# A change to a kernel

A Trainium2 kernel in Tile. Each change is traced through the code before it is run; then its result is given, and at the end why.

## The inputs

From the reference program:

~~~python
kernel_name = 'mk_gnn_preln_d2_gnn_r8_2dc41a'
~~~

The reference program's inputs, by name, type and shape:

~~~text
x: float32 [12500, 128]
src: int32 [400000]
dst: int32 [400000]
edge_attr_42: float32 [400000, 42]
edge_weight: float32 [400000]
node_vec: float32 [12500]
L0_gnn_w_rel1: float32 [10, 128, 128]
L0_gnn_root1: float32 [128, 128]
L0_gnn_b1: float32 [128]
L0_gnn_w_rel2: float32 [10, 128, 128]
L0_gnn_root2: float32 [128, 128]
L0_gnn_b2: float32 [128]
L1_gnn_W_l: float32 [128, 128]
L1_gnn_W_r: float32 [128, 128]
L1_gnn_att: float32 [4, 32]
L1_gnn_bias: float32 [128]
~~~

## The kernel

This version passes the check below. Parts that the changes do not touch are left out, as marked.

~~~python
from contextlib import ExitStack
import concourse.bass as bass
import concourse.tile as tile
from concourse import mybir
from concourse.bass import ds
from concourse.masks import make_identity
from concourse._compat import with_exitstack
F32 = mybir.dt.float32
I32 = mybir.dt.int32
BF16 = mybir.dt.bfloat16
AF = mybir.ActivationFunctionType
OP = mybir.AluOpType
AX = mybir.AxisListType
DRAM = bass.MemoryType.DRAM
PSUM = bass.MemoryType.PSUM
P = 128
J = 25
U = 5
LOW = -1.0e30
# ... lines 20 to 39 left out
):
    nc = tc.nc
    N, D = x.shape
# ... lines 43 to 46 left out
    H, C = att.shape
    assert D == P and H * C == P and N >= P
    G = E // (P * J)
# ... lines 50 to 52 left out
    NP = N + P
    LB = 512
    LM = -(-(G * NW + U) // LB) * LB
    JC = 4
    CHUNKS = [(j, min(JC, J - j)) for j in range(0, J, JC)]
    JH = (J + 1) // 2
    HALVES = [(0, JH), (JH, J - JH)]
    RO = D + 2 * H
    consts = ctx.enter_context(tc.tile_pool(name="consts", bufs=1))
    dram = ctx.enter_context(tc.tile_pool(name="dram", bufs=1, space=DRAM))
# ... lines 63 to 65 left out
    ident = consts.tile([P, P], F32, name="ident")
# ... lines 67 to 70 left out
    pcol = consts.tile([P, 1], F32, name="pcol")
    nc.gpsimd.iota(pcol, pattern=[[0, 1]], base=0, channel_multiplier=1,
                   allow_small_or_imprecise_dtypes=True)
# ... lines 74 to 88 left out
    def normed(pool, xt):
        st = pool.tile([P, nc.vector.BN_STATS_DIM], F32, name="st")
# ... lines 91 to 93 left out
        sd = pool.tile([P, 1], F32, name="sd")
# ... lines 95 to 108 left out
    def transform(load, w_rel, root, b, table, acc, residual):
        with tc.tile_pool(name="tw", bufs=1) as wp, tc.tile_pool(name="tx", bufs=3) as xp, \
                tc.tile_pool(name="tp", bufs=2, space=PSUM) as psum:
# ... lines 112 to 118 left out
            for r in starts:
                hT = load(xp, psum, r)
                ts = xp.tile([P, (R + 1) * D], F32, name="ts")
# ... lines 122 to 147 left out
    edges = ctx.enter_context(tc.tile_pool(name="edges", bufs=1))
    src_i = edges.tile([P, G, J], I32, name="src_i")
    dst_f = edges.tile([P, G, J], F32, name="dst_f")
# ... lines 151 to 156 left out
    def analyse():
        with tc.tile_pool(name="an", bufs=1) as ap, tc.tile_pool(name="anp", bufs=1, space=PSUM) as pp:
# ... lines 159 to 197 left out
            br = ap.tile([1, G + 1], F32, name="br")
# ... lines 199 to 212 left out
            for k, (j0, n) in enumerate(HALVES):
                ch = ap.tile([P, G], F32, name=f"ch{k}")
                nc.vector.tensor_reduce(ch, wide[:, :, j0:j0 + n - 1], AX.X, OP.add)
                nc.vector.tensor_reduce(bad[:, 6 + k:7 + k], ch, AX.X, OP.max)
            nc.vector.tensor_scalar(bad[:, 6:8], bad[:, 6:8], 1.5, None, op0=OP.is_gt)
            worst = ap.tile([P, 1], F32, name="worst")
            nc.vector.tensor_reduce(worst, bad, AX.X, OP.max)
# ... lines 220 to 223 left out
            nc.tensor.matmul(pb[:, 0, :], ones[0:1, :], br[:, :G], start=True, stop=True)
# ... lines 225 to 227 left out
    def first_table():
        with tc.tile_pool(name="vw", bufs=1) as wp, tc.tile_pool(name="vx", bufs=3) as xp, \
                tc.tile_pool(name="vp", bufs=2, space=PSUM) as psum:
# ... lines 231 to 235 left out
            nc.sync.dma_start(b1c, b1.rearrange("(d o) -> d o", o=1))
            nc.sync.dma_start(accT_d[:, NP - P:], zero[:, :P])
            tv = t1_d.rearrange("(n r) d -> n (r d)", r=R)
            for r in starts:
                hT = load_x(xp, psum, r)
                ts = xp.tile([P, R * D], F32, name="ts")
                for k, c in enumerate(range(0, R * D, 512)):
                    n = min(512, R * D - c)
                    ps = psum.tile([P, 512], F32, name="ps")
                    nc.tensor.matmul(ps[:, :n], hT, wall[:, c:c + n], start=True, stop=True)
                    if k % 2:
                        nc.scalar.copy(ts[:, c:c + n], ps[:, :n])
                    else:
                        nc.vector.tensor_copy(ts[:, c:c + n], ps[:, :n])
                pa = psum.tile([P, P], F32, name="pa")
                nc.tensor.matmul(pa, wall[:, R * D:], hT, start=True, stop=True)
                at = xp.tile([P, P], F32, name="at")
                nc.scalar.activation(at, pa, AF.Identity, bias=b1c)
                nc.scalar.dma_start(tv[r:r + P, :], ts)
# ... lines 255 to 260 stand in the diff
            t2_d = sd.tile([NP * R, D], F32, name="t2_d")
# ... lines 262 to 270 stand in the diff
            iotab = sk.tile([P, P], BF16, name="iotab")
            nc.vector.tensor_copy(iotab, iota)
            ecol = sk.tile([P, G], F32, name="ecol")
            nc.vector.tensor_scalar(ecol, eb, pcol, None, op0=OP.is_equal)
            prr = sk.tile([P, G], F32, name="prr")
            nc.vector.tensor_sub(prr, prl, bb)
            nxr = sk.tile([P, G], F32, name="nxr")
# ... lines 278 to 289 stand in the diff
                    th = sq.tile([P, G], F32, name="th")
                    nc.vector.tensor_tensor(th, dst_f[:, :, 0], other, op=OP.is_equal)
                    nc.vector.tensor_mul(th, th, one)
                    pt = sqp.tile([P, P], F32, name="pt")
                    nc.tensor.transpose(pt[:G, :], th, ident)
                    pa = sq.tile([P, P], F32, name="pa")
                    nc.vector.tensor_copy(pa[:G, :], pt[:G, :])
                    nc.scalar.dma_start(pas_d[:, k, :], pa[:G, :])
                    pr = sq.tile([P, P], F32, name="pr")
                    nc.vector.tensor_scalar(pr[:G, :], pt[:G, :], -LOW, LOW, op0=OP.mult, op1=OP.add)
                    nc.scalar.dma_start(pen_d[:, k, :], pr[:G, :])
            def rows_tile(pool, name):
                t = pool.tile([P, D + 1], F32, name=name)
                return t[:, :D], t.bitcast(I32)[0:1, D:]
            def base(cell, g):
                nc.sync.dma_start(cell, dst[g * P * J:g * P * J + 1].rearrange("(o e) -> o e", o=1))
                return nc.sync.value_load(cell, min_val=0, max_val=N - P if g < G - 1 else N)
            def gather(pool, table, ids, n):
                xs = pool.tile([P, J, n], F32, name="xs")
                for j in range(J):
                    nc.gpsimd.indirect_dma_start(
# ... lines 311 to 324 stand in the diff
                def gather_halves(pool, table, ids):
                    xs = []
                    for j0, n in HALVES:
                        x = pool.tile([P, JH, D], F32, name="xs")
                        for j in range(n):
                            nc.gpsimd.indirect_dma_start(
                                out=x[:, j, :], out_offset=None, in_=table,
                                in_offset=bass.IndirectOffsetOnAxis(ap=ids[:, j0 + j:j0 + j + 1], axis=0))
                        xs.append(x)
                    return xs
                def by_slot(pool, g, k):
                    j0, n = HALVES[k]
                    wk = pool.tile([P, 2, JH], F32, name="wk")
                    for c, op in enumerate((OP.is_equal, OP.not_equal)):
                        nc.vector.scalar_tensor_tensor(wk[:, c, :n], dst_f[:, g, j0:j0 + n], dst_f[:, g, j0:j0 + 1],
                                                       w[:, g, j0:j0 + n], op0=op, op1=OP.mult)
                    return wk
                def half_sums(yp, rp, wk, xs, k):
                    n = HALVES[k][1]
                    y = yp.tile([P, 2, JH, D], F32, name="y")
                    nc.vector.tensor_mul(y[:, :, :n, :], xs[:, None, :n, :].to_broadcast([P, 2, n, D]),
                                         wk[:, :, :n, None].to_broadcast([P, 2, n, D]))
                    r = rp.tile([P, 2, D], F32, name="r")
                    nc.vector.tensor_reduce(r, y[:, :, :n, :].rearrange("p c j d -> p c d j"), AX.X, OP.add)
                    return r
                def products(yp, wk, xs, k):
                    n = HALVES[k][1]
                    y = yp.tile([P, 2, D, JH], F32, name="y")
                    for j in range(n):
                        for c in range(2):
                            nc.scalar.activation(y[:, c, :, j], xs[:, j, :], AF.Copy, scale=wk[:, c, j:j + 1])
                    return y
                def product_sums(rp, y, k):
                    n = HALVES[k][1]
                    r = rp.tile([P, 2, D], F32, name="r")
                    nc.vector.tensor_reduce(r, y[:, :, :, :n], AX.X, OP.add)
                    return r
                def one_hots(sp, g):
                    s = sp.tile([P, 4, P], F32, name="s")
# ... lines 364 to 368 left out
                def sums(ps, s, rs, rows):
                    for k in range(2):
                        for c in range(2):
                            a, b = s[:, 2 * k + c, :], rs[k][:, c, :]
                            if not rows:
                                a, b = b, a
                            nc.tensor.matmul(ps, a, b, start=(k == 0 and c == 0), stop=(k == 1 and c == 1),
                                             skip_group_check=True)
                def layer1():
                    with tc.tile_pool(name="fk", bufs=1) as kp, tc.tile_pool(name="fx", bufs=6) as xp, \
                            tc.tile_pool(name="fm", bufs=2) as mp, tc.tile_pool(name="fw", bufs=2) as wp, \
                            tc.tile_pool(name="fs", bufs=2) as sp, tc.tile_pool(name="fy", bufs=2) as yp, \
                            tc.tile_pool(name="fc", bufs=5) as cp, tc.tile_pool(name="fr", bufs=6) as rp, \
                            tc.tile_pool(name="fp", bufs=1, space=PSUM) as p1, \
                            tc.tile_pool(name="fp2", bufs=2, space=PSUM) as p2, \
                            tc.tile_pool(name="fp3", bufs=2, space=PSUM) as p3:
# ... lines 385 to 406 left out
                        def prepare(g, m, ke):
                            z = m[:, :, A0:A0 + R]
                            mx = wp.tile([P, J], F32, name="mx")
                            nc.vector.tensor_reduce(mx, z, AX.X, OP.max)
                            lt = wp.tile([P, J, R], F32, name="lt")
                            nc.vector.tensor_tensor(lt, z, mx[:, :, None].to_broadcast([P, J, R]), op=OP.not_equal)
                            nc.vector.scalar_tensor_tensor(lt, lt, float(R), iotar, op0=OP.mult, op1=OP.add)
                            rel = wp.tile([P, J], F32, name="rel")
                            nc.vector.tensor_reduce(rel, lt, AX.X, OP.min)
                            nc.vector.scalar_tensor_tensor(idx[:, g, :], src_i[:, g, :], float(R), rel,
                                                           op0=OP.mult, op1=OP.add)
                            rh = rp.tile([P, R, J], F32, name="rh")
                            nc.vector.tensor_tensor(rh, iota[:, :R, None].to_broadcast([P, R, J]),
                                                    rel[:, None, :].to_broadcast([P, R, J]), op=OP.is_equal)
                            rm = rp.tile([P, R, J], F32, name="rm")
                            nc.scalar.copy(rm, rh)
                            u = wp.tile([P, R, J], F32, name="u")
                            d = wp.tile([P, R, J], F32, name="d")
                            scan_up(u, ke, rh)
                            scan_down(d, ke, rh, OP.add)
                            pr = p1.tile([R, 2, P], F32, name="pr")
                            nc.tensor.transpose(pr[:, 0, :], u[:, :, J - 1], ident)
                            nc.tensor.transpose(pr[:, 1, :], d[:, :, 0], ident)
                            ro = cp.tile([R, 2, P], F32, name="ro")
                            nc.scalar.copy(ro, pr)
                            return rh, rm, ke, ro
                        def flat(t):
                            return t.rearrange("p r j -> p (r j)")
                        def scan_up(out, keep, data):
                            nc.vector.tensor_tensor_scan(flat(out), keep[:, :R * J], flat(data), 0.0,
                                                         op0=OP.mult, op1=OP.add)
                        def scan_down(out, keep, data, op):
                            nc.vector.tensor_tensor_scan(flat(out)[:, ::-1], keep[:, R * J:0:-1], flat(data)[:, ::-1],
                                                         0.0, op0=OP.mult, op1=op)
# ... lines 441 to 444 left out
                        def inflow(g, rs, ps, before):
                            tr = wp.tile([R, P + 1], F32, name="tr")
                            if g:
                                nc.scalar.copy(tr[:, 0:1], before[:, P:])
                            else:
                                nc.vector.memset(tr[:, 0:1], 0.0)
                            nc.vector.tensor_tensor_scan(tr[:, 1:], ps[g][:, 0, :], rs[g][3][:, 0, :], tr[:, 0:1],
                                                         op0=OP.mult, op1=OP.add)
                            br = wp.tile([R, P + 8], F32, name="br")
                            if g < G - 1:
                                nc.vector.tensor_tensor_scan(br[:, P + 7:P - 1:-1], ps[g + 1][:, 1, 7::-1],
                                                             rs[g + 1][3][:, 1, 7::-1], 0.0, op0=OP.mult, op1=OP.add)
                            else:
                                nc.vector.memset(br[:, P:P + 1], 0.0)
                            nc.vector.tensor_tensor_scan(br[:, P - 1::-1], ps[g][:, 1, ::-1], rs[g][3][:, 1, ::-1],
                                                         br[:, P:P + 1], op0=OP.mult, op1=OP.add)
                            pc = p1.tile([P, 2, R], F32, name="pc")
                            nc.tensor.transpose(pc[:, 0, :], tr[:, :P], ident[:R, :R])
                            nc.tensor.transpose(pc[:, 1, :], br[:, 1:P + 1], ident[:R, :R])
                            io = cp.tile([P, 2, R], F32, name="io")
                            nc.scalar.copy(io, pc)
                            return io, tr
# ... lines 467 to 480 left out
                            at = cp.tile([P, P + 1], F32, name="at")
# ... lines 482 to 501 left out
                        def table(g, hT, xb, b):
                            ts = wp.tile([P, (R + 1) * D], F32, name="ts")
# ... lines 504 to 513 left out
                        ms, rs, ps, ios, xs, pss, nodes, hTs = {}, {}, {}, {}, {}, {}, {}, {}
# ... lines 515 to 517 left out
                        with tc.manual_schedule():
                            for t in range(-4, G + 3):
# ... lines 520 to 550 left out
                                if 0 <= q < G:
# ... lines 552 to 554 left out
                                    xs.pop(q)
                def layer2():
                    with tc.tile_pool(name="hk", bufs=1) as kp, tc.tile_pool(name="hx", bufs=6) as xp, \
                            tc.tile_pool(name="hs", bufs=2) as sp, tc.tile_pool(name="hy", bufs=2) as yp, \
                            tc.tile_pool(name="hc", bufs=4) as cp, \
                            tc.tile_pool(name="hp", bufs=2, space=PSUM) as p2:
                        bob = bcast_row(kp, bias, "bob")
                        wlr = kp.tile([P, XW + D], F32, name="wlr")
                        nc.sync.dma_start(wlr[:, :D], w_l)
                        nc.sync.dma_start(wlr[:, XW:], w_r)
                        attk = kp.tile([P, H], F32, name="attk")
# ... lines 566 to 570 left out
                        pt = p2.tile([P, P], F32, name="ptr")
                        nc.tensor.transpose(pt, wlr[:, :D], ident)
                        wT = kp.tile([P, P], F32, name="wT")
                        nc.vector.tensor_copy(wT, pt)
                        pa = p2.tile([P, 512], F32, name="pt")
                        nc.tensor.matmul(pa[:, :H], wT, attk, start=True, stop=True)
                        nc.vector.tensor_copy(wlr[:, D:XW], pa[:, :H])
                        def load_node(g):
                            ac, cell = rows_tile(cp, "ac")
                            b = base(cell, g)
                            nc.sync.dma_start(ac, acc2_d[g])
                            return ac, b
                        def node(g, sm, ac):
                            x2 = cp.tile([P, D], F32, name="x2")
                            nc.vector.tensor_add(x2, sm, ac)
                            hn = normed(cp, x2)
                            x2b = cp.tile([P, D], F32, name="x2b")
                            nc.vector.tensor_add(x2b, x2, bob)
                            nc.sync.dma_start(x2_d[g], x2b)
                            return hn
                        def table(g, hT, b):
                            pt = p2.tile([P, 512], F32, name="pt")
                            nc.tensor.matmul(pt[:, :XW + D], hT, wlr, start=True, stop=True)
# ... lines 594 to 608 stand in the diff
                                if t < G:
                                    xs[t] = gather_halves(xp, t2_d[:N * R, :], idx[:, t, :])
                                q = t - 2
                                if 0 <= q < G:
                                    nodes[q] = load_node(q)
                                    sms[q] = cp.tile([P, D], F32, name="sm")
                                    nc.scalar.copy(sms[q], pss.pop(q))
                                q = t - 1
                                if 0 <= q < G:
                                    ps = pss[q] = p2.tile([P, D], F32, name="ps")
                                    ss = one_hots(sp, q)
                                    sums(ps, ss, [half_sums(yp, sp, by_slot(p2, q, k), xs[q][k], k) for k in range(2)],
                                         True)
                                    xs.pop(q)
                                    if q:
                                        nc.tensor.matmul(ps[0:1, :], ecol[:, q - 1:q], sms[q - 1],
                                                         start=False, stop=True, skip_group_check=True)
                                q = t - 2
                                if 0 <= q < G:
                                    hns[q] = node(q, sms[q], nodes[q][0])
                                q = t - 3
                                if 0 <= q < G:
                                    hTs[q] = relu_T(cp, p2, hns.pop(q))
                                q = t - 4
                                if 0 <= q < G:
# ... lines 634 to 642 stand in the diff
                nc.sync.dma_start(att8, att.rearrange("(o h) c -> o (h c)", o=1).to_broadcast([P, D]))
                nc.vector.tensor_scalar_mul(att8, att8, 0.8)
                lows = kp.tile([H, 1], F32, name="lows")
# ... lines 646 to 727 stand in the diff
                        nc.vector.tensor_mul(
                            xw[:, :, :, :C], xs[:, j0:j0 + JW, :D].rearrange("p j (h c) -> p j h c", h=H),
                            xw[:, :, :, C:].to_broadcast([P, JW, H, C]))
                        s = sp.tile([P, JW, P], F32, name="s")
                        nc.vector.tensor_tensor(s, iotab[:, None, :].to_broadcast([P, JW, P]),
                                                dst_b[:, g, j0:j0 + JW, None].to_broadcast([P, JW, P]),
# ... lines 734 to 750 stand in the diff
                    if g < G - 1:
# ... lines 752 to 765 stand in the diff
            dram = actx.enter_context(tc.tile_pool(name="adram", bufs=1, space=DRAM))
            acon = actx.enter_context(tc.tile_pool(name="acon", bufs=1))
            ed_d = dram.tile([G, P, 4 * J], I32, name="ed_d")
            acc1_d = dram.tile([NP, D], F32, name="acc1_d")
            w_d = dram.tile([G, P, J], F32, name="w_d")
            lst_d = dram.tile([2, LM], I32, name="lst_d")
            cnt_d = dram.tile([NP, R], F32, name="cnt_d")
            t2_d = dram.tile([N * R, D], F32, name="t2_d")
            acc2_d = dram.tile([NP, D], F32, name="acc2_d")
            xl_d = dram.tile([N, D], F32, name="xl_d")
            xr_d = dram.tile([NP, D], F32, name="xr_d")
            acc3_d = dram.tile([NP, RO], F32, name="acc3_d")
            init3 = acon.tile([P, RO], F32, name="init3")
            nc.vector.memset(init3, 0.0)
            nc.vector.memset(init3[:, D + H:], LOW)
            mt = acon.tile([1, 1], I32, name="mt")
            with tc.tile_pool(name="prep", bufs=1) as prep, tc.tile_pool(name="prepw", bufs=3) as pw, \
                    tc.tile_pool(name="prepp", bufs=2, space=PSUM) as pps:
                ext = prep.tile([P, 2, G], F32, name="ext")
                nc.vector.tensor_reduce(ext[:, 0, :], dst_f, AX.X, OP.min)
                nc.vector.tensor_reduce(ext[:, 1, :], dst_f, AX.X, OP.max)
                lohi = prep.tile([G, 2], F32, name="lohi")
                for k, op in ((0, OP.min), (1, OP.max)):
                    pt = pps.tile([P, P], F32, name="pt")
                    nc.tensor.transpose(pt[:G, :], ext[:, k, :], ident)
                    nc.vector.tensor_reduce(lohi[:, k:k + 1], pt[:G, :], AX.X, op)
                thr = prep.tile([G, NW], F32, name="thr")
                nc.gpsimd.iota(thr, pattern=[[P, NW]], base=0, channel_multiplier=0,
# ... lines 794 to 799 left out
                nc.vector.tensor_reduce(nk, ge, AX.X, OP.add)
                before = prep.tile([G, G], F32, name="before")
                nc.vector.tensor_scalar(before, iota[:G, :G], pcol[:G], None, op0=OP.is_gt)
# ... lines 803 to 807 left out
                pm = pps.tile([P, 2], F32, name="pst")
# ... lines 809 to 832 left out
                for g in range(G):
# ... lines 834 to 836 left out
                    mx = pw.tile([P, J], F32, name="mx")
# ... lines 838 to 854 left out
            def first_sums():
                with tc.tile_pool(name="ew", bufs=3) as wp, tc.tile_pool(name="ep", bufs=2, space=PSUM) as psum:
                    for r in [*starts, NP - P]:
                        at = wp.tile([P, P], F32, name="at")
# ... lines 859 to 868 left out
            def item_loop(load, work):
                end = nc.values_load(mt[0:1, 0:1], min_val=G, max_val=G * NW)
                with tc.tile_pool(name="items", bufs=1) as ip:
                    with tc.For_i(0, end, U) as i:
# ... lines 873 to 884 left out
                        for u in range(U):
                            now = ahead
# ... lines 887 to 893 left out
            def load_targets(pool, g):
                db = pool.tile([P, P, J], I32, name="db")
# ... lines 896 to 901 left out
            def targets_by_node(pool, db, base):
                sid = pool.tile([P, 1], F32, name="sid")
                nc.vector.tensor_add(sid, pcol, base)
                st = pool.tile([P, J, P], F32, name="st")
# ... lines 906 to 912 left out
            def gather(pool, table, ids):
                xs = pool.tile([P, J, D], F32, name="xs")
                for j in range(J):
                    nc.gpsimd.indirect_dma_start(
                        out=xs[:, j, :], out_offset=None, in_=table,
                        in_offset=bass.IndirectOffsetOnAxis(ap=ids[:, j:j + 1], axis=0))
                return xs
# ... lines 920 to 925 left out
            def count_edges():
                with tc.tile_pool(name="cw", bufs=2) as wp, tc.tile_pool(name="cs", bufs=6) as sp, \
                        tc.tile_pool(name="cp", bufs=2, space=PSUM) as psum:
                    def load(g, b):
                        return load_edges(wp, g)
# ... lines 931 to 940 left out
            def rgcn(table, acc, first):
                with tc.tile_pool(name="rw", bufs=2) as wp, tc.tile_pool(name="rs", bufs=6) as sp, \
                        tc.tile_pool(name="rp", bufs=2, space=PSUM) as psum:
                    def load(g, b):
                        ed = load_edges(wp, g)
                        xs = gather(wp, table, ed[:, 0, :])
                        if first:
                            cn = wp.tile([P, R], F32, name="cn")
                            nc.sync.dma_start(cn, cnt_d[ds(b, P), :])
                            return ed, xs, load_targets(wp, g), cn
                        w = wp.tile([P, J], F32, name="w")
                        nc.sync.dma_start(w, w_d[ds(g, 1)].rearrange("g p j -> (g p) j"))
                        return ed, xs, w
                    def weights(g, base, ed, db, cn):
                        st = targets_by_node(wp, db, base)
# ... lines 956 to 958 left out
                        pc = psum.tile([P, J, R], F32, name="pc")
# ... lines 960 to 982 left out
            def gat_tables():
                with tc.tile_pool(name="gw", bufs=1) as wp, tc.tile_pool(name="gx", bufs=3) as xp, \
                        tc.tile_pool(name="gp", bufs=2, space=PSUM) as psum:
# ... lines 986 to 996 left out
                        ts = xp.tile([P, 2 * D], F32, name="ts")
# ... lines 998 to 1001 left out
            def gat():
                with tc.tile_pool(name="aw", bufs=2) as wp, tc.tile_pool(name="ac", bufs=3) as cp, \
                        tc.tile_pool(name="as", bufs=6) as sp, tc.tile_pool(name="ak", bufs=1) as kp, \
                        tc.tile_pool(name="ap", bufs=2, space=PSUM) as psum:
# ... lines 1006 to 1011 left out
                    def load(g, b):
                        ed = load_edges(wp, g)
                        xs = gather(wp, xl_d, ed[:, 1, :])
                        db = load_targets(wp, g)
                        xr = wp.tile([P, D], F32, name="xr")
                        nc.sync.dma_start(xr, xr_d[ds(b, P), :])
                        return ed, xs, db, xr
# ... lines 1019 to 1025 left out
                            pz = psum.tile([P, JC, P], F32, name="pz")
# ... lines 1027 to 1031 left out
                            zs = cp.tile([P, JC, P], F32, name="zs")
                            nc.scalar.mul(zs[:, :n, :], pz[:, :n, :], 0.2)
                            nc.vector.tensor_max(lz[:, j0:j0 + n, :], pz[:, :n, :], zs[:, :n, :])
                            mk = cp.tile([P, JC, P], F32, name="mk")
# ... lines 1036 to 1062 left out
                        po = psum.tile([P, D + H], F32, name="po")
# ... lines 1064 to 1081 left out
            def finish():
                with tc.tile_pool(name="fw", bufs=1) as wp, tc.tile_pool(name="fx", bufs=3) as xp:
                    bb = bcast_row(wp, bias, "bb")
                    for r in starts:
                        xt = xp.tile([P, D], F32, name="xt")
                        nc.sync.dma_start(xt, acc2_d[r:r + P, :])
                        ac = xp.tile([P, RO], F32, name="ac")
                        nc.sync.dma_start(ac, acc3_d[r:r + P, :])
                        dn = xp.tile([P, H], F32, name="dn")
                        nc.vector.tensor_scalar_add(dn, ac[:, D:D + H], 1e-16)
                        nc.vector.reciprocal(dn, dn)
                        o = xp.tile([P, D], F32, name="o")
                        nc.vector.tensor_mul(o.rearrange("p (h c) -> p h c", h=H),
                                             ac[:, :D].rearrange("p (h c) -> p h c", h=H),
                                             dn[:, :, None].to_broadcast([P, H, C]))
                        nc.vector.tensor_add(o, o, bb)
                        nc.vector.tensor_add(o, o, xt)
                        nc.scalar.dma_start(out[r:r + P, :], o)
# ... lines 1100 to 1116 left out
def kernel(**inputs):
# ... lines 1118 to 1124 left out
    for name in _INS:
        a = _np.ascontiguousarray(inputs[name])
        arrays[f"in_{name}_dram"] = a
        args.append(nc.dram_tensor(f"in_{name}_dram", a.shape, _mybir.dt.from_np(a.dtype), kind="ExternalInput").ap())
# ... lines 1129 to 1134 left out
~~~

## The check

Each version is built for the chip and then run in the instruction-level simulator with its race detector on. The run must end, and the outputs must be finite and agree with the reference within bounds. A version can fail by a data race, a semaphore race, a deadlock, NaN or inf, wrong values, a read of memory that it has not written, or a refusal by the build. The simulator fills memory that was never written with NaN and refuses most reads of bytes that still belong to an earlier tile. Tile gives a tile its slot at its first write; tiles of one tag take their slots in the order in which the code first writes them, while other ready work may be reordered; a deadlock over slots is found when the kernel is built.

## Change 1, to the kernel above

~~~diff
--- before.py
+++ after.py
@@ -255,6 +255,7 @@
                 nc.sync.dma_start(accT_d[:, r:r + P], at)
     def sorted_edges():
         JW = 5
+        JP = 7
         AW = C + 1
         XW = D + H
         with tc.tile_pool(name="sd", bufs=1, space=DRAM) as sd, tc.tile_pool(name="sk", bufs=1) as sk:
@@ -262,9 +263,9 @@
             acc2_d = sd.tile([G, P, D], F32, name="acc2_d")
             x2_d = sd.tile([G, P, D], F32, name="x2_d")
             xl_d = sd.tile([NP, XW], F32, name="xl_d")
-            xr_d = sd.tile([NP, 3 * D], BF16, name="xr_d")
+            xr_d = sd.tile([NP, D], F32, name="xr_d")
             o_d = sd.tile([NP, D], F32, name="o_d")
-            drow_d = sd.tile([G, J, P], BF16, name="drow_d")
+            drow_d = sd.tile([G, 4, P], BF16, name="drow_d")
             pas_d = sd.tile([G, 2, P], F32, name="pas_d")
             pen_d = sd.tile([G, 2, P], F32, name="pen_d")
             t2v = t2_d.rearrange("(n r) d -> n (r d)", r=R)
@@ -278,12 +279,12 @@
             nc.vector.tensor_sub(nxr, nxf, bb)
             nc.vector.tensor_sub(dst_f, dst_f, bb[:, :, None].to_broadcast([P, G, J]))
             with tc.tile_pool(name="sq", bufs=3) as sq, tc.tile_pool(name="sqp", bufs=2, space=PSUM) as sqp:
-                for j in range(J):
+                for k, j in enumerate((0, JH - 1, JH, J - 1)):
                     pt = sqp.tile([P, P], F32, name="pt")
                     nc.tensor.transpose(pt[:G, :], dst_f[:, :, j], ident)
                     dr = sq.tile([P, P], BF16, name="dr")
                     nc.vector.tensor_copy(dr[:G, :], pt[:G, :])
-                    nc.scalar.dma_start(drow_d[:, j, :], dr[:G, :])
+                    nc.scalar.dma_start(drow_d[:, k, :], dr[:G, :])
                 one = sq.tile([P, G], F32, name="one")
                 nc.vector.tensor_tensor(one, dst_f[:, :, 0], dst_f[:, :, J - 1], op=OP.is_equal)
                 for k, other in enumerate((prr, nxr)):
@@ -311,14 +312,6 @@
                         out=xs[:, j, :], out_offset=None, in_=table,
                         in_offset=bass.IndirectOffsetOnAxis(ap=ids[:, j:j + 1], axis=0))
                 return xs
-            def load_rows(pool, g):
-                db = pool.tile([P, J * P], BF16, name="db")
-                nc.sync.dma_start(db, drow_d[g:g + 1].rearrange("o j p -> o (j p)").to_broadcast([P, J * P]))
-                return db
-            def by_node(pool, db):
-                st = pool.tile([P, J, P], BF16, name="st")
-                nc.vector.tensor_scalar(st.rearrange("q j p -> q (j p)"), db, pcol, None, op0=OP.is_equal)
-                return st
             with tc.tile_pool(name="mid", bufs=1) as mid:
                 idx = mid.tile([P, G, J], I32, name="idx")
                 w = mid.tile([P, G, J], F32, name="w")
@@ -594,15 +587,7 @@
                             ts = cp.tile([P, XW + D], F32, name="ts")
                             nc.scalar.copy(ts, pt[:, :XW + D])
                             nc.sync.dma_start(xl_d[ds(b, P), :], ts[:, :XW])
-                            xr = ts[:, XW:]
-                            xp3 = cp.tile([P, 3, D], BF16, name="xp3")
-                            for k in range(3):
-                                nc.scalar.copy(xp3[:, k, :], xr)
-                                if k < 2:
-                                    rest = cp.tile([P, D], F32, name=f"rest{k}")
-                                    nc.vector.tensor_sub(rest, xr, xp3[:, k, :])
-                                    xr = rest
-                            nc.sync.dma_start(xr_d[ds(b, P), :], xp3.rearrange("p k d -> p (k d)"))
+                            nc.sync.dma_start(xr_d[ds(b, P), :], ts[:, XW:])
                         xs, nodes, hns, hTs, pss, sms = {}, {}, {}, {}, {}, {}
                         with tc.manual_schedule():
                             for t in range(G + 4):
@@ -634,9 +619,10 @@
                                     table(q, hTs.pop(q), nodes.pop(q)[1])
                 layer1()
                 layer2()
-            with tc.tile_pool(name="gk", bufs=1) as kp, tc.tile_pool(name="gx", bufs=4) as xp, \
+            PARTS = [(j0 + a, min(JP, n - a), k) for k, (j0, n) in enumerate(HALVES) for a in range(0, n, JP)]
+            with tc.tile_pool(name="gk", bufs=1) as kp, tc.tile_pool(name="gx", bufs=5) as xp, \
                     tc.tile_pool(name="gw", bufs=2) as wp, tc.tile_pool(name="gs", bufs=3) as sp, \
-                    tc.tile_pool(name="gc", bufs=4) as cp, \
+                    tc.tile_pool(name="gc", bufs=4) as cp, tc.tile_pool(name="gn", bufs=6) as np_, \
                     tc.tile_pool(name="gp", bufs=1, space=PSUM) as p1, \
                     tc.tile_pool(name="gp2", bufs=2, space=PSUM) as p2:
                 att8 = kp.tile([P, D], F32, name="att8")
@@ -646,82 +632,104 @@
                 nc.vector.memset(lows, LOW)
                 dst_b = kp.tile([P, G, J], BF16, name="dst_b")
                 nc.scalar.copy(dst_b, dst_f)
-                pm = kp.tile([P, G, J + 1], BF16, name="pm")
+                pm = kp.tile([P, G, J], BF16, name="pm")
                 nc.vector.memset(pm, LOW)
-                nc.vector.tensor_tensor(pm[:, :, 1:J], dst_b[:, :, 1:], dst_b[:, :, :J - 1], op=OP.not_equal)
-                nc.vector.tensor_scalar_mul(pm[:, :, 1:J], pm[:, :, 1:J], LOW)
-                mf = kp.tile([P, G, J], BF16, name="mf")
-                ml = kp.tile([P, G, J], BF16, name="ml")
-                for m, other in ((mf, prr), (ml, nxr)):
-                    nc.vector.tensor_tensor(m, dst_f, other[:, :, None].to_broadcast([P, G, J]), op=OP.not_equal)
-                    nc.vector.tensor_scalar_mul(m, m, LOW)
-                def scores(g, before):
-                    xs = gather(xp, xl_d[:N, :], src_i[:, g, :], XW)
-                    xrt = wp.tile([P, 3 * D + 2], BF16, name="xr")
-                    b = base(xrt.bitcast(I32)[0:1, 3 * D // 2:], g)
-                    nc.sync.dma_start(xrt[:, :3 * D], xr_d[ds(b, P), :])
-                    xr = xrt[:, :3 * D].rearrange("p (k d) -> p k d", k=3)
-                    pen = cp.tile([H, 2, P], F32, name="pen")
+                nc.vector.tensor_tensor(pm[:, :, 1:], dst_b[:, :, 1:], dst_b[:, :, :J - 1], op=OP.not_equal)
+                nc.vector.tensor_scalar_mul(pm[:, :, 1:], pm[:, :, 1:], LOW)
+                ends = []
+                for k, (j, other) in enumerate(((0, prr), (J - 1, nxr))):
+                    e = kp.tile([P, G], F32, name=f"ends{k}")
+                    nc.vector.tensor_tensor(e, dst_f[:, :, j], other, op=OP.not_equal)
+                    nc.vector.tensor_scalar_mul(e, e, LOW)
+                    ends.append((e, j))
+                def flat(t):
+                    return t.rearrange("p h j -> p (h j)")
+                def scan_up(out, pen, data):
+                    nc.vector.tensor_tensor_scan(flat(out), pen[:, :H * J], flat(data), LOW, op0=OP.add, op1=OP.max)
+                def scan_down(out, pen, data):
+                    nc.vector.tensor_tensor_scan(flat(out)[:, ::-1], pen[:, H * J:0:-1], flat(data)[:, ::-1], LOW,
+                                                 op0=OP.add, op1=OP.max)
+                def load(g):
+                    t = np_.tile([P, D + 1], F32, name="xr")
+                    b = base(t.bitcast(I32)[0:1, D:], g)
+                    nc.sync.dma_start(t[:, :D], xr_d[ds(b, P), :])
+                    db = wp.tile([P, 4, P], BF16, name="db")
+                    nc.sync.dma_start(db, drow_d[g:g + 1].to_broadcast([P, 4, P]))
+                    pen = np_.tile([H, 2, P], F32, name="pen")
                     nc.sync.dma_start(pen, pen_d[g:g + 1].to_broadcast([H, 2, P]))
-                    st = by_node(wp, load_rows(wp, g))
-                    sc = cp.tile([P, H, J], F32, name="sc")
-                    for j0, n in CHUNKS:
-                        pz = p2.tile([P, JC, P], F32, name="pz")
-                        nc.tensor.matmul(pz[:, :n, :], ident, xs[:, j0:j0 + n, :D], start=True, stop=False,
-                                         skip_group_check=True)
-                        for j in range(n):
-                            for k in range(3):
-                                nc.tensor.matmul(pz[:, j, :], st[:, j0 + j, :], xr[:, k, :], start=False,
-                                                 stop=(k == 2), skip_group_check=True)
-                        lr = sp.tile([P, JC, P], F32, name="lr")
-                        nc.scalar.activation(lr[:, :n, :], pz[:, :n, :], AF.Relu)
-                        nc.vector.tensor_mul(lr[:, :n, :], lr[:, :n, :],
-                                             att8[:, None, :].to_broadcast([P, n, P]))
-                        nc.vector.tensor_reduce(sc[:, :, j0:j0 + n].rearrange("p h j -> p j h"),
-                                                lr[:, :n, :].rearrange("p j (h c) -> p j h c", h=H), AX.X, OP.add)
+                    return t[:, :D], db, pen, b
+                def prepare(g, xr, db):
+                    st = wp.tile([P, 4, P], F32, name="st")
+                    nc.vector.tensor_scalar(st, db, pcol, None, op0=OP.is_equal)
+                    mk = wp.tile([P, J], F32, name="mk")
+                    for j0, n in HALVES:
+                        nc.vector.tensor_scalar(mk[:, j0:j0 + n], dst_f[:, g, j0:j0 + n], dst_f[:, g, j0:j0 + 1], None,
+                                                op0=OP.not_equal)
+                    pk = wp.tile([P, H + 1, J], F32, name="pk")
+                    nc.scalar.copy(pk, pm[:, g, None, :].to_broadcast([P, H + 1, J]))
+                    xn = p1.tile([P, 4, D], F32, name="xn")
+                    for k in range(4):
+                        nc.tensor.matmul(xn[:, k, :], st[:, k, :], xr, start=True, stop=True)
+                    return xn, mk.bitcast(I32), flat(pk)
+                def first_xr(xn, part):
+                    j0, n, k = part
+                    z = p2.tile([P, JP, D], F32, name="z")
+                    nc.scalar.copy(z[:, :n, :], xn[:, 2 * k, None, :].to_broadcast([P, n, D]))
+                    return z
+                def scores(z, xs, xn, mk, sc, part):
+                    j0, n, k = part
+                    z = z[:, :n, :]
+                    nc.vector.copy_predicated(z, mk[:, j0:j0 + n, None].to_broadcast([P, n, D]),
+                                              xn[:, 2 * k + 1, None, :].to_broadcast([P, n, D]))
+                    nc.vector.tensor_add(z, xs[:, j0:j0 + n, :D], z)
+                    lr = sp.tile([P, JP, D], F32, name="lr")
+                    nc.vector.scalar_tensor_tensor(lr[:, :n, :], z, 0.0, att8[:, None, :].to_broadcast([P, n, D]),
+                                                   op0=OP.max, op1=OP.mult)
+                    nc.vector.tensor_reduce(sc[:, :, j0:j0 + n].rearrange("p h j -> p j h"),
+                                            lr[:, :n, :].rearrange("p j (h c) -> p j h c", h=H), AX.X, OP.add)
+                def maxima(xs, sc, pk):
                     nc.vector.tensor_add(sc, sc, xs[:, :, D:].rearrange("p j h -> p h j"))
-                    up = cp.tile([P, H, J], F32, name="up")
-                    dn = cp.tile([P, H, J], F32, name="dn")
-                    for h in range(H):
-                        nc.vector.tensor_tensor_scan(up[:, h, :], pm[:, g, :J], sc[:, h, :], LOW,
-                                                     op0=OP.add, op1=OP.max)
-                        nc.vector.tensor_tensor_scan(dn[:, h, ::-1], pm[:, g, :0:-1], sc[:, h, ::-1], LOW,
-                                                     op0=OP.add, op1=OP.max)
-                    pr = p1.tile([H, 2, P], F32, name="pr")
+                    sm = cp.tile([P, H, J], F32, name="sm")
+                    nc.scalar.copy(sm, sc)
+                    up = wp.tile([P, H, J], F32, name="up")
+                    scan_up(up, pk, sc)
+                    dn = wp.tile([P, H, J], F32, name="dn")
+                    scan_down(dn, pk, sc)
+                    pr = p1.tile([P, 2 * P], F32, name="px")[:H, :].rearrange("h (k p) -> h k p", k=2)
                     nc.tensor.transpose(pr[:, 0, :], up[:, :, J - 1], ident)
                     nc.tensor.transpose(pr[:, 1, :], dn[:, :, 0], ident)
                     ro = cp.tile([H, 2, P], F32, name="ro")
                     nc.scalar.copy(ro, pr)
-                    tr = cp.tile([H, P + 1], F32, name="tr")
+                    return sm, ro
+                def inflow(g, ros, pens, before):
+                    tr = wp.tile([H, P + 1], F32, name="tr")
                     nc.scalar.copy(tr[:, 0:1], before[:, P:] if g else lows)
-                    nc.vector.tensor_tensor_scan(tr[:, 1:], pen[:, 0, :], ro[:, 0, :], tr[:, 0:1],
+                    nc.vector.tensor_tensor_scan(tr[:, 1:], pens[g][:, 0, :], ros[g][:, 0, :], tr[:, 0:1],
                                                  op0=OP.add, op1=OP.max)
-                    fn = cp.tile([H, 8], F32, name="fn")
-                    nc.vector.tensor_tensor_scan(fn[:, ::-1], pen[:, 1, 7::-1], ro[:, 1, 7::-1], LOW,
-                                                 op0=OP.add, op1=OP.max)
-                    return xs, sc, up, dn, pen, ro, tr, fn
-                def rows(g, now, after, before):
-                    xs, sc, up, dn, pen, ro, tr, _ = now
-                    x2, cell = rows_tile(cp, "x2")
-                    nc.sync.dma_start(x2, x2_d[g])
-                    b = base(cell, g)
-                    br = cp.tile([H, P + 1], F32, name="br")
-                    nc.scalar.copy(br[:, P:], lows if after is None else after[-1][:, 0:1])
-                    nc.vector.tensor_tensor_scan(br[:, P - 1::-1], pen[:, 1, ::-1], ro[:, 1, ::-1], br[:, P:],
-                                                 op0=OP.add, op1=OP.max)
-                    pc = p1.tile([P, 2, H], F32, name="pc")
+                    br = wp.tile([H, P + 8], F32, name="br")
+                    if g < G - 1:
+                        nc.vector.tensor_tensor_scan(br[:, P + 7:P - 1:-1], pens[g + 1][:, 1, 7::-1],
+                                                     ros[g + 1][:, 1, 7::-1], LOW, op0=OP.add, op1=OP.max)
+                    else:
+                        nc.scalar.copy(br[:, P:P + 1], lows)
+                    nc.vector.tensor_tensor_scan(br[:, P - 1::-1], pens[g][:, 1, ::-1], ros[g][:, 1, ::-1],
+                                                 br[:, P:P + 1], op0=OP.add, op1=OP.max)
+                    pc = p1.tile([P, 2 * P], F32, name="px")[:, :2 * H].rearrange("p (k h) -> p k h", k=2)
                     nc.tensor.transpose(pc[:, 0, :], tr[:, :P], ident[:H, :H])
-                    nc.tensor.transpose(pc[:, 1, :], br[:, 1:], ident[:H, :H])
-                    io = cp.tile([P, 2, H], F32, name="io")
+                    nc.tensor.transpose(pc[:, 1, :], br[:, 1:P + 1], ident[:H, :H])
+                    io = wp.tile([P, 2, H], F32, name="io")
                     nc.scalar.copy(io, pc)
-                    mx = cp.tile([P, H, J], F32, name="mx")
-                    nc.vector.tensor_max(mx, up, dn)
-                    for k, m in enumerate((mf, ml)):
-                        for h in range(H):
-                            nc.vector.scalar_tensor_tensor(mx[:, h, :], m[:, g, :], io[:, k, h:h + 1], mx[:, h, :],
-                                                           op0=OP.add, op1=OP.max)
+                    return io, tr
+                def less_maxima(g, sc, sm, io, pk):
+                    for k, (e, j) in enumerate(ends):
+                        nc.vector.scalar_tensor_tensor(sm[:, :, j], io[:, k, :], e[:, g:g + 1], sm[:, :, j],
+                                                       op0=OP.add, op1=OP.max)
+                    up = wp.tile([P, H, J], F32, name="up")
+                    scan_up(up, pk, sm)
+                    mx = wp.tile([P, H, J], F32, name="dn")
+                    scan_down(mx, pk, up)
                     nc.vector.tensor_sub(sc, sc, mx)
-                    po = p2.tile([P, H * AW], F32, name="po")
+                def sums(g, xs, sc, po, before):
                     for j0 in range(0, J, JW):
                         xw = sp.tile([P, JW, H, AW], F32, name="xw")
                         nc.scalar.activation(xw[:, :, :, C], sc[:, :, j0:j0 + JW].rearrange("p h j -> p j h"), AF.Exp)
@@ -734,17 +742,16 @@
                                                 op=OP.is_equal)
                         for j in range(JW):
                             nc.tensor.matmul(po, s[:, j, :], xw[:, j].rearrange("p h a -> p (h a)"),
-                                             start=(j0 + j == 0), stop=(j0 + j == J - 1),
-                                             skip_group_check=True)
+                                             start=(j0 + j == 0), stop=(j0 + j == J - 1), skip_group_check=True)
                     if g:
                         nc.tensor.matmul(po[0:1, :], ecol[:, g - 1:g], before, start=False, stop=True,
                                          skip_group_check=True)
-                    sm = cp.tile([P, H, AW], F32, name="sm")
-                    nc.scalar.copy(sm.rearrange("p h a -> p (h a)"), po)
-                    rd = cp.tile([P, H, 1], F32, name="rd")
+                def finish(g, sm, x2, b):
+                    sm = sm.rearrange("p (h a) -> p h a", h=H)
+                    rd = wp.tile([P, H, 1], F32, name="rd")
                     nc.vector.tensor_scalar_add(rd, sm[:, :, C:], 1e-16)
                     nc.vector.reciprocal(rd, rd)
-                    o = cp.tile([P, D], F32, name="o")
+                    o = wp.tile([P, D], F32, name="o")
                     nc.vector.tensor_mul(o.rearrange("p (h c) -> p h c", h=H), sm[:, :, :C],
                                          rd.to_broadcast([P, H, C]))
                     nc.vector.tensor_add(o, o, x2)
@@ -752,14 +759,51 @@
                         nc.sync.dma_start(out[ds(b, P), :], o)
                     if g >= G - 2:
                         nc.sync.dma_start(o_d[ds(b, P), :], o)
-                    return sm.rearrange("p h a -> p (h a)")
-                l = {}
-                sm = None
-                for g in range(G + 1):
-                    if g < G:
-                        l[g] = scores(g, l[g - 1][6] if g else None)
-                    if g:
-                        sm = rows(g - 1, l[g - 1], l[g] if g < G else None, sm)
+                xs, xn, xr, dbs, bs, pens, scs, sms, ros, pks, x2s, pos, sums_of = ({} for _ in range(13))
+                tr = None
+                with tc.manual_schedule():
+                    for t in range(G + 4):
+                        if t < G:
+                            xs[t] = gather(xp, xl_d[:N, :], src_i[:, t, :], XW)
+                            xr[t], dbs[t], pens[t], bs[t] = load(t)
+                        q = t - 3
+                        if 0 <= q < G:
+                            x2s[q] = cp.tile([P, D], F32, name="x2")
+                            nc.sync.dma_start(x2s[q], x2_d[q])
+                        q = t - 4
+                        if 0 <= q < G:
+                            sums_of[q] = cp.tile([P, H * AW], F32, name="su")
+                            nc.scalar.copy(sums_of[q], pos.pop(q))
+                        q = t - 1
+                        if 0 <= q < G:
+                            scs[q] = cp.tile([P, H, J], F32, name="sc")
+                            zs = [first_xr(xn[q][0], p) for p in PARTS[:2]]
+                        q = t - 3
+                        if 0 <= q < G:
+                            io, tr = inflow(q, ros, pens, tr)
+                        q = t - 1
+                        if 0 <= q < G:
+                            for i, p in enumerate(PARTS[:2]):
+                                scores(zs[i], xs[q], *xn[q][:2], scs[q], p)
+                                zs.append(first_xr(xn[q][0], PARTS[2 + i]))
+                        q = t - 4
+                        if 0 <= q < G:
+                            finish(q, sums_of[q], x2s.pop(q), bs.pop(q))
+                        q = t - 3
+                        if 0 <= q < G:
+                            less_maxima(q, scs[q], sms.pop(q), io, pks.pop(q))
+                        q = t - 1
+                        if 0 <= q < G:
+                            for i, p in enumerate(PARTS[2:]):
+                                scores(zs[2 + i], xs[q], *xn[q][:2], scs[q], p)
+                            pks[q] = xn.pop(q)[2]
+                            sms[q], ros[q] = maxima(xs[q], scs[q], pks[q])
+                        if t < G:
+                            xn[t] = prepare(t, xr.pop(t), dbs.pop(t))
+                        q = t - 3
+                        if 0 <= q < G:
+                            pos[q] = p1.tile([P, H * AW], F32, name="po")
+                            sums(q, xs.pop(q), scs.pop(q), pos[q], sums_of.pop(q - 1, None))
                 nc.sync.dma_start(out[N - P:N, :], o_d[N - P:N, :])
     def any_edges():
         with ExitStack() as actx:
~~~

### Trace

1. The diff in order.
 - Hunk 1 adds `JP = 7`.
 - Hunk 2 makes `xr_d` F32 `[NP, D]` and `drow_d` `[G, 4, P]`.
 - Hunk 3 fills only slots 0, JH-1, JH, J-1 of `drow_d`.
 - Hunk 4 drops `load_rows` and `by_node`.
 - Hunk 5 stores `ts[:, XW:]` straight to `xr_d`.
 - Hunk 6 adds `PARTS`, raises `gx` from 4 to 5 buffers and adds pool `gn` with 6.
 - Hunk 7 rewrites the attention phase: masks `pm` and `ends`, then `load`, `prepare`, `first_xr`, `scores`, `maxima`, `inflow`, `less_maxima`.
 - Hunks 7 and 8 split the rest of `rows` into `sums` and `finish`, and hunk 9 adds a loop of G+4 trips under `tc.manual_schedule()`.

2. `drow_d`. J = 25 gives JH = 13 and HALVES = [(0,13),(13,12)]. The four slots are 0, 12, 13 and 24, the first and last of each half. The writer fills `drow_d[:, k, :]` for k = 0..3, and `db` reads exactly `[P, 4, P]`. Every byte has a writer.

3. `PARTS`. Half 0 gives (0,7,0) and (7,6,0); half 1 gives (13,7,1) and (20,5,1). That is four parts covering slots 0..24, so `PARTS[2 + i]` for i = 0, 1 stays in range. `sc` is filled completely before `maxima` reads it.

4. PSUM. `xn` is 4·128·4 = 2048 bytes, one bank. `px` is 1024 bytes and `po` stays within its one-bank allocation, one bank each. `z` is 7·128·4 = 3584 bytes, two banks, times two buffers. The sum is 3 + 4 = 7 of 8 banks. It fits.

5. Do the four matmuls with `start=True` in the one bank of `xn` spoil each other? The Trainium skill's PSUM page says such a matmul clears written-bits over the bank, not data. Each writes its own 128 columns and none accumulates later, so the values stand.

6. Operands of `scores`. `copy_predicated` takes its mask from SBUF (`mk` viewed as I32, where 1.0 is a nonzero pattern) and its data from `xn` in PSUM. `tensor_add(z, xs, z)` has one PSUM input, and `scalar_tensor_tensor` reads `z` from PSUM and `att8` from SBUF. The limit of one PSUM tensor input on that PSUM page holds for each. All PSUM writes are F32.

7. Scans over flattened heads. `pm[:, :, 0]` keeps LOW, so each head's first column in `pk` adds LOW to the carried maximum and resets it. The down scan begins at pen index H·J, the first entry of the extra row, also LOW. The extra `H + 1` row therefore has a purpose, and the values remain finite.

8. Ring of `xs` in `gx`: gathered at trip t, last read by `sums` at trip t+3. Four are live, with five slots. `pen` in `gn`: loaded at t, last read by `inflow` at t+3, six slots. Both have room.

9. Rings in `gc`, four slots. `sc` and `sm` are written at t+1 and last read at t+3. `ro` is written at t+1 and read by `inflow` at t+2 and t+3. `x2` and `su` live for at most two trips. These close.

10. Rings in `gw`, `tc.tile_pool(name="gw", bufs=2)`. `db` and `st` live only until `prepare` of their trip. `mk` is written at t and read at t+1, before the next `prepare`. `tr` is read one trip later. `up` and `dn` are used twice per trip, but each use ends before the next begins.

11. `pk` is in the same pool: `pk = wp.tile([P, H + 1, J], F32, name="pk")`, written by `nc.scalar.copy(pk, ...)` in `prepare`. It is returned as `flat(pk)`, saved with `pks[q] = xn.pop(q)[2]` at trip q+1, and last read by `less_maxima(q, scs[q], sms.pop(q), io, pks.pop(q))` at trip q+3. Are two slots enough for that span?

12. Run by hand with G at least 3.
 - Trip 0 ends with `prepare(0)`; pk0 takes slot A.
 - Trip 1 runs `maxima` on pk0, then `prepare(1)`; pk1 takes slot B.
 - Trip 2 runs `maxima` on pk1, then `prepare(2)`; pk2 needs slot A.
 - pk0 still has readers ahead: `scan_up` and `scan_down` in `less_maxima(0)` at trip 3.
 The first write of pk2 must therefore wait for work written one trip later.

13. Could trip 3's `less_maxima(0)` run while that write waits? It needs `io` from `inflow(0)`, which is written with `nc.scalar.copy(io, pc)`, after `nc.scalar.copy(tr[:, 0:1], ...)`. Both stand on ScalarE behind the copy into pk2. The skill's TensorE page states that ScalarE's queue is strict FIFO, so they cannot overtake it once the order is as written. The block is under `tc.manual_schedule()`, so the written order is taken as the issue order. By data alone `less_maxima(0)` does not need pk2, so only that order closes the cycle: copy to pk2 → release of pk0 → scans of `less_maxima(0)` → `io` → ScalarE queue → copy to pk2.

14. Is G at least 3? The line `G = E // (P * J)` is printed, but the line that sets E is not. The code's treatment of `G - 1` and `G - 2` and its pipeline of G+4 trips suggest more than two groups. For a middle trip t the same clash recurs: pk(t) wants the slot of pk(t-2), whose last read is at trip t+1.

15. Other places, briefly. `xn` has one slot: `prepare(t)` comes after trip t's last `scores`. `po` is copied out at the start of the next trip, before its slot is wanted. `z` has two slots: `first_xr` of part 2 follows `scores` of part 0. `ros[g + 1]` exists one trip before `inflow(g)`. No second fault shows.

16. Weighing. The values, PSUM and the other rings hold. The two-slot ring for `pk`, whose tile spans four trips, gives a circular wait at trip 2 in the fixed order, before any output of this phase. The forecast is a deadlock over slots, found when the kernel is built. The remaining doubts are a G below 3 or a scheduler that moves the copy.

Verdict before the run: it deadlocks (chance of passing: 6 in 100).

### Result

The version deadlocked.

~~~text
DeadlockException: Deadlock detected!
Tile pk_48000 (needed by I-48001, InstTensorCopy from kernel.py::669) is waiting for a slot of tag 'pk' (without tag= or offset=, a tile's tag is its name) of pool 'gw' (bufs=2); all of that tag's slots are held by pk_47710, pk_47855.
Tile xs_48449 (needed by I-48452, InstDMACopy from kernel.py::311) is waiting for a slot of tag 'xs' (without tag= or offset=, a tile's tag is its name) of pool 'gx' (bufs=5); all of that tag's slots are held by xs_47613, xs_47717, xs_47862, xs_48007, xs_48223.
If the tiles on a line above must be live at the same time, raise bufs= for their tag or give some of them another tag.
  line 1175, in kernel: with _tile.TileContext(nc) as tc:
~~~

## Trying a fix

Steps 11 to 13 found this fault: `pk_48000` is group 2's mask; `pk_47710` and `pk_47855` hold both `gw` slots. The five held `xs` slots follow from it. This repair supplies three `pk` slots; `gs` has `bufs=3` and leaves other `gw` tags alone.

~~~diff
--- before.py
+++ after.py
@@ -666,5 +666,5 @@
                         nc.vector.tensor_scalar(mk[:, j0:j0 + n], dst_f[:, g, j0:j0 + n], dst_f[:, g, j0:j0 + 1], None,
                                                 op0=OP.not_equal)
-                    pk = wp.tile([P, H + 1, J], F32, name="pk")
+                    pk = sp.tile([P, H + 1, J], F32, name="pk")
                     nc.scalar.copy(pk, pm[:, g, None, :].to_broadcast([P, H + 1, J]))
                     xn = p1.tile([P, 4, D], F32, name="xn")
~~~

`less_maxima(t)` is written before `prepare(t + 3)`, so three slots hold every live `pk`, and the fourth tile finds its slot's last reader already written. The `xs` wait should vanish with it, since four of five slots suffice. The cost is one more slot of 100·(H + 1) bytes per partition, a small SBUF risk. The larger doubt is a race or wrong value that the failed build hid; the traced rings show none. Chance of passing: 88 in 100.

The patched version passed the check.

The pass confirms that three slots suffice for `pk` and that nothing hidden behind the refused build fails the check; the patched version was not run on a chip. The patch cures the fault and adds no ordering. It keeps the whole change and gives up only the space of one more slot. By the same count `bufs=3` for `gw` would give `pk` its third slot too, at the cost of a third slot for all its tags; that version was not run, and it needs the SBUF room.

## Why change 1 failed

The rule that decides the case: the tiles of a tag share that tag's `bufs` slots, a slot passes on only after the last use of its tile, and a first write that waits for a slot deadlocks where that use, or something it needs, stands behind the write, here in the fixed order of step 13. Before the change the scans read `pm[:, g, :J]` straight from `kp`, where one tile held the masks of all groups, so no slot for a mask was ever waited for.

On a chip. The build stops while the instructions are being ordered, so no program exists and nothing reaches a chip.

The trace in hindsight. The forecast of a deadlock was right. Steps 11 to 13 decided it, and they hold.

The run of the patched version bears out step 8 on `xs`, step 9 on the `gc` rings and step 4 on the 7 of 8 banks, as far as the check reaches.

Step 14 left open whether G is at least 3, since the line that sets E is not printed. Five gathered `xs` tiles and a sixth that waits put G at 6 or more. Step 13 took `tc.manual_schedule()` to keep the written order; the deadlock agrees with that for the queue of ScalarE. The order did not hold back the gathers on GpSimd: those of groups 3 and 4 are written after the copy into the third `pk`, and their `xs` tiles already held slots.

To carry over. When a loop is rewritten as a software pipeline under `tc.manual_schedule()`, count for each tag the tiles still awaiting a use when the next is first written, and compare that plus one with the `bufs` of that tag. If the count is larger, that first write waits for a use written after it, and the two deadlock where that use, or something it needs, stands behind the write in data or in an engine's order.
